# A change to a kernel

A Trainium2 kernel in raw Bass. Each change is traced through the code before it is run; then its result is given, and at the end why.

## The inputs

From the reference program:

~~~python
kernel_name = 'mk_macaron_d1_jaxref_r8_7b21a2'
_drawn_inputs = setup_inputs
def setup_inputs(seed: int=0):
    np.random.seed(seed)
    _w = jnp.asarray
    def _L0_attn_setup():
        import jax, jax.numpy as jnp
        import numpy as np
        HIDDEN = 256
        N_HEADS = 16
        N_KV_HEADS = 4
        HEAD_DIM = 128
        THETA = 10000.0
        MASK_NEG = -2.3819763e+38
        def apply_rotary_emb(x, theta=THETA):
            B, S, H, D = x.shape
            half = D // 2
            freqs = 1.0 / theta ** (jnp.arange(0, D, 2, dtype=jnp.float32) / D)
            ang = jnp.arange(S, dtype=jnp.float32)[:, None] * freqs[None, :]
            cos = jnp.cos(ang)[None, :, None, :]
            sin = jnp.sin(ang)[None, :, None, :]
            xf = x.astype(jnp.float32)
            x1, x2 = (xf[..., :half], xf[..., half:])
            real = x1 * cos - x2 * sin
            imag = x1 * sin + x2 * cos
            return jnp.concatenate([real, imag], axis=-1).astype(x.dtype)
        key = jax.random.key(seed)
        k1, k2, k3 = jax.random.split(key, 3)
        B, S = (2, 256)
        lim_qkv = 1.0 / np.sqrt(HIDDEN)
        lim_o = 1.0 / np.sqrt(N_HEADS * HEAD_DIM)
        x = jax.random.normal(k1, (B, S, HIDDEN), dtype=jnp.float32)
        Wqkv = jax.random.uniform(k2, (HIDDEN, (N_HEADS + 2 * N_KV_HEADS) * HEAD_DIM), minval=-lim_qkv, maxval=lim_qkv, dtype=jnp.float32)
        Wo = jax.random.uniform(k3, (N_HEADS * HEAD_DIM, HIDDEN), minval=-lim_o, maxval=lim_o, dtype=jnp.float32)
        return {'x': x, 'Wqkv': Wqkv, 'Wo': Wo}
    _L0_attn_in = _L0_attn_setup()
    def _L0_ffn_setup():
        import jax, jax.numpy as jnp
        import numpy as np
        B, T, D, F, E, K = (2, 128, 256, 96, 16, 2)
        key = jax.random.key(seed)
        k0, k1, k2, k3, k4 = jax.random.split(key, 5)
        scale = 0.02
        return {'x': jax.random.normal(k0, (B, T, D), dtype=jnp.float32), 'router_w': jax.random.normal(k1, (D, E), dtype=jnp.float32) * scale, 'gate_w': jax.random.normal(k2, (E, D, F), dtype=jnp.float32) * scale, 'up_w': jax.random.normal(k3, (E, D, F), dtype=jnp.float32) * scale, 'down_w': jax.random.normal(k4, (E, F, D), dtype=jnp.float32) * scale}
    _L0_ffn_in = _L0_ffn_setup()
    _d = {'L0_attn_x': _L0_attn_in['x'], 'L0_attn_Wqkv': _L0_attn_in['Wqkv'], 'L0_attn_Wo': _L0_attn_in['Wo'], 'L0_ffn_router_w': _L0_ffn_in['router_w'], 'L0_ffn_gate_w': _L0_ffn_in['gate_w'], 'L0_ffn_up_w': _L0_ffn_in['up_w'], 'L0_ffn_down_w': _L0_ffn_in['down_w']}
    _x0 = _d['L0_attn_x']
    _d['L0_attn_x'] = jax.random.normal(jax.random.fold_in(jax.random.key(seed), 1), (4, 512, 256), dtype=_x0.dtype)
    del _x0
    return _d
def setup_inputs(seed=0):
    import zlib
    import numpy as np
    out = dict(_drawn_inputs(seed))
    spreads = {}
    factors = {'L0_ffn_router_w': 8.0,
     'L0_ffn_gate_w': 7.789,
     'L0_ffn_up_w': 7.719,
     'L0_ffn_down_w': 7.69}
    for name, (base, spread) in spreads.items():
        noise = np.random.default_rng([zlib.crc32(name.encode()), seed]).standard_normal(out[name].shape)
        drawn = base * np.exp(spread * noise) if base else spread * noise
        out[name] = jnp.asarray(drawn.astype(out[name].dtype))
    for name, factor in factors.items():
        out[name] = (out[name] * factor).astype(out[name].dtype)
    return out
~~~

## The kernel

This version passes the check below. Parts that the changes do not touch are left out, as marked.

~~~python
from contextlib import ExitStack
import concourse.bass as bass
import numpy as np
from concourse import mybir
F32 = mybir.dt.float32
# ... lines 6 to 11 stand in the diff
P = 128
EPS = 1e-5
TOP = 3.4028234e38
class Pool:
    def __init__(self, z, p, n, b0, b1, tiles, halves):
        self.p, self.n, self.b0, self.b1, self.tiles, self.halves = p, n, b0, b1, tiles, halves
        self.nt = (b1 - b0) * z.T
        self.t0 = b0 * z.T
        self.nh = self.nt // 2
        self.pairs = 2 * self.nt * P
        self.tokens = n * z.N + self.t0
        self.ns = z.E - 1 + -(-(2 * self.nt * P - (z.E - 1)) // P)
        self.end = tiles + self.ns
class Sizes:
    def __init__(self, x, wqkv, wo, router, gate):
        self.B, self.S, self.D = x
        self.E, _, self.F = gate
        self.T = self.S // P
# ... lines 30 to 33 left out
        self.N = self.B * self.T
# ... lines 35 to 41 left out
def program(nc, A, z, ctx):
    B, S, D, E, F, T, K, G, KV, N = z.B, z.S, z.D, z.E, z.F, z.T, z.K, z.G, z.KV, z.N
    pools = []
    for n, b0, b1 in ((0, 0, 1), (0, 1, B), (1, 0, B - 1), (1, B - 1, B)):
        before = pools[-1] if pools else None
        pools.append(Pool(z, len(pools), n, b0, b1, before.end if before else 0,
                          before.halves + before.nh if before else 0))
    MT = max(q.nt for q in pools)
    NFIRST = pools[1].end
    def sb(name, shape, dt, at=ctx):
        return at.enter_context(nc.sbuf_tensor("sb_" + name, shape, dt))
    def sem(name):
        return ctx.enter_context(nc.semaphore(name))
# ... lines 55 to 59 left out
    def routing(at, name):
        nt = MT if name == "C" else N
        return {
            "L": sb("L" + name, [P, MT * E], F32, at),
            "cf": sb("cf" + name, [P, K * E + E + 1], F32, at),
            "stats": sb("fstats" + name, [P, nt, 6], F32, at),
            "mv": sb("fmv" + name, [P, 5, nt], F32, at),
            "rs": sb("frs" + name, [P, 4, nt], F32, at),
            "lm": sb("lm" + name, [P, 5 if name == "C" else 7, MT], F32, at),
# ... lines 69 to 71 left out
            "lg": sb("lg" + name, [P, 3, MT * E], F32, at),
            "mb": sb("mb" + name, [P, 2, MT * E], BF16, at),
            "cb": sb("cb" + name, [P, 2 * P + MT * E + T * E], BF16, at),
            "ex": sb("ex" + name, [P, 7, E], F32, at),
            "exi": sb("exi" + name, [P, 2, E], I32, at),
            "pf": sb("pf" + name, [P, 2, MT], F32, at),
# ... lines 78 to 80 left out
    RW = D + 1
    with ExitStack() as own:
        sb("wF_below", [P, 40, 512], F32, own)
        lxC = sb("lxC", [P, 1, 512], F32, own)
        C = routing(own, "C")
# ... lines 86 to 93 left out
    wgt = sb("wgt", [P, N], F32)
# ... lines 95 to 100 left out
    mv = sb("mv", [P, 5, T], F32)
    rs = sb("rs", [P, 4, T], F32)
# ... lines 103 to 117 left out
    rinv = sb("rinv", [P, 4, G], F32)
    ps = ctx.enter_context(nc.psum_tensor("ps", [P, 8, 512], F32))
    xs = [nc.dram_tensor(f"xs{n}", (pools[n].pairs + P, RW), F32) for n in range(2)]
# ... lines 121 to 126 stand in the diff
    zero_set = sem("zero_set")
    zero_out = [sem(f"zero_out{n}") for n in range(2)]
    w_hi = sem("w_hi")
# ... lines 130 to 136 left out
    stat_step = sem("stat_step")
# ... lines 138 to 140 left out
    xn_done = [sem(f"xn_done{p}") for p in range(4)]
# ... lines 142 to 144 left out
    logit_done = sem("logit_done")
    lcopy_done = sem("lcopy_done")
    gap_done = sem("gap_done")
# ... lines 148 to 151 left out
    to_done = sem("to_done")
# ... lines 153 to 155 left out
    weight_done = sem("weight_done")
    first_in = [sem(f"first_in{r}") for r in range(FR)]
    second_set = sem("second_set")
    scattered = [sem(f"scattered{p}") for p in range(4)]
    xg_in = [sem(f"xg_in{r}") for r in range(XR)]
    xt_ps = sem("xt_ps")
# ... lines 162 to 168 left out
    y_evac = sem("y_evac")
    y_out = [sem(f"y_out{r}") for r in range(RING)]
    acc_in = [sem(f"acc_in{t}") for t in range(N)]
# ... lines 172 to 198 left out
    SBANK, TBANK, OBANK, WBANK, JBANK = 0, 3, 5, 6, 7
# ... lines 200 to 210 left out
    KCOL, VCOL, VALUES = G, G + 1, G + 2
# ... lines 212 to 254 left out
    def group_order(engine, g, table=None, first=False):
# ... lines 256 to 327 left out
        at = (col % 2) * D + k * P
# ... lines 329 to 331 left out
        at = (hq % 2) * D
# ... lines 333 to 335 left out
        at = (EVEN, ODD)[n] + 3
# ... lines 337 to 352 left out
    def tile_at(q, s):
# ... lines 354 to 356 left out
        flat, base = ((wF_flat, 20 * 512), (wA_flat, 27 * 512))[q.n]
        return flat[:, base + r * RW:base + (r + 1) * RW]
    def rows_of(q):
        if q.p == 2:
            return rowC[:]
        flat, at = (wF_flat, 24 * 512 + q.t0 * RW) if q.n == 0 else (wA_flat, 24 * 512)
        return flat[:, at:at + q.nt * RW].rearrange("p (j c) -> p j c", c=RW)
    def row(q, j):
        return rows_of(q)[:, j, 0:D]
    def a0_row(t):
        return xf[:].rearrange("p k s -> p (k s)")[:, t * D:(t + 1) * D]
# ... lines 368 to 380 stand in the diff
        return per_token(q, "lm", (5 if q.p == 0 else 3) + i)
    def onehot(q, i):
# ... lines 383 to 389 stand in the diff
    def upper(q):
        return ROUTE[q.p]["cb"][:, 0:P]
    def ones(q):
        return ROUTE[q.p]["cb"][:, P:2 * P]
    def resets(q):
        at = 2 * P if q.nt == MT else 2 * P + MT * E
        return ROUTE[q.p]["cb"][:, at:at + q.nt * E]
    def lx(q, h):
# ... lines 398 to 416 stand in the diff
        return ps[:, rank_bank(q), 2 * MT * E:2 * MT * E + E]
    def copies(q, h):
        return (1, 2, 3 + h, 3 + pools[2].nh)[q.p]
    def x_at(s):
        return ps[:, XBANKS[s % 2], 0:K * P]
# ... lines 422 to 438 left out
    def spread(items, extra, start=0.0, end=1.0):
        items = list(items)
        L = len(items)
        at = [int(L * (start + (end - start) * j / max(len(extra), 1))) for j in range(len(extra))]
# ... lines 443 to 448 left out
    def turn_of(engine, b):
# ... lines 450 to 468 left out
                    items = spread(items, [("power", 0, 2 * B)], 0.8, 0.85)
            out += items
# ... lines 471 to 477 stand in the diff
        "act": {0: [(0, 0.4, range(0, 8))], 1: [(0.13, 0.28, range(12, 16))]},
        "dve": {0: [(0.73, 0.74, range(0, 2)), (0.87, 0.89, range(2, 4)), (0.92, 0.98, range(4, 6))], 1: [(0.48, 0.86, range(12, 19))], 2: [(0.17, 0.51, range(20, 23))]},
# ... lines 480 to 495 left out
    def third_bank(h):
        g, i, j = LOGIT_AFTER[h]
        return TBANK + (tiles_before(g * T + i) + j + 1) % 2
# ... lines 499 to 501 left out
    def third_pool(engine, g, items):
        due = [(int(len(items) * (start + (end - start) * j / len(steps))), n)
               for start, end, steps in SHARES[engine].get(g, []) for j, n in enumerate(steps)]
        out, after = [], AFTER[engine].get(g, {})
        for at, (what, k, n) in enumerate(items):
            out += [("third", 0, step) for place, step in due if place == at]
            out.append((what, k, n))
            step = after.get(f"{what},{k - (g or KV) * T},{n}")
# ... lines 510 to 519 left out
    def steps(n):
        first, second = pools[2 * n:2 * n + 2]
# ... lines 522 to 529 left out
        at = 36 * 512 + (s % RING) * D
# ... lines 531 to 573 left out
    def _(sp):
        def router_constants(q):
            sp.dma_start(ROUTE[q.p]["cf"][:], A["cf"]).then_inc(cf_in, 16)
        def rank_constants(q):
            sp.dma_start(ROUTE[q.p]["cb"][:], A["cb"]).then_inc(cb_in, 16)
# ... lines 579 to 653 left out
    def _(act):
# ... lines 655 to 663 left out
        def normalise(q, j):
            mv_q, rs_q = ROUTE[q.p]["mv"][:, 4], ROUTE[q.p]["rs"][:, 1]
            t = q.t0 + j
            if q.p < 2:
                act.wait_ge(ln_done, 1)
                at = t
            elif j < early.shape[2]:
                act.wait_ge(ln_done, 1 + j // T + 1)
                mv_q, rs_q, at = early[:, 0], early[:, 1], j
            else:
                act.wait_ge(ln_done, B)
                at = j - early.shape[2]
            if q.p == 2:
                act.wait_ge(proj_done, projected(0 if j < EARLY_ROWS else 1))
            nc.scalar.activation(row(q, j), x[:, t // T, t % T], ACT.Identity, bias=mv_q[:, at:at + 1],
                                 scale=rs_q[:, at:at + 1]).then_inc(xn_done[q.p], 1)
        def lx_copy(q, h):
            at = q.halves + h
            act.wait_ge(lt_done, at + 1)
            if at >= 2:
                act.wait_ge(logit_done, at if q.p == 2 else at - 1)
            nc.scalar.activation(lx(q, h), ps[:, lx_bank(q, h)], ACT.Copy).then_inc(lx_done, 1)
# ... lines 686 to 734 left out
        def ax_part(b, kk, n):
            act.wait_ge(proj_done, n + 1)
            nc.scalar.activation(xh_at(kk), ps[:, JBANK], ACT.Copy).then_inc(proj_act, 1)
        def task(b, k, col, counts=None):
            c = counts_of(b, k, col, counts)
            bank = bank_of_task(k, c)
# ... lines 741 to 744 left out
            if col == VCOL:
                act.wait_ge(rope_sum, c[1] - slot_left(col))
                nc.scalar.activation(ropeB[:, rope_slot(col)], ps[:, bank], ACT.Copy).then_inc(proj_act, 1)
                return
            if col == VALUES:
                if k >= 0:
                    act.wait_ge(pv_done, b * PB + max(tiles_before(g * T - T), 1))
                nc.scalar.activation(v_at(g, 0), ps[:, bank], ACT.Copy).then_inc(proj_act, 1)
# ... lines 753 to 760 left out
            nc.scalar.activation(ropeB[HP:P, slot], ps[0:HP, bank], ACT.Copy, scale=scale).then_inc(proj_act, 1)
        def rope_hi(b, k, col, counts=None):
# ... lines 763 to 768 left out
            first, dst, part = (first_k(g), k_at(g, 0), slice(0, S)) if col == KCOL else \
# ... lines 770 to 772 left out
        def exp(b, k, h):
# ... lines 774 to 776 left out
            own = prob[k % 2][:, h, 0:(i + 1) * P]
            nc.scalar.activation(own, own, ACT.Exp, scale=-1.0, bias=nmax[:, k % 2, h:h + 1],
                                 accum_out=ssum[:, k % 2, h:h + 1]).then_inc(exp_done, 1)
        def pt_his(b, k, j):
# ... lines 781 to 785 left out
            nc.scalar.activation(pT_at(tb, 0), ps[:, TBANK + tb % 2], ACT.Copy).then_inc(pt_hi, 1)
        def a_his(b, k):
# ... lines 788 to 790 left out
            nc.scalar.activation(a_at(k, 0), ps[:, OBANK], ACT.Copy).then_inc(a_hi, 1)
# ... lines 792 to 819 left out
        for h in range(pools[0].nh):
            lx_copy(pools[0], h)
        for j in range(4):
            normalise(pools[1], j)
        gap_tanh(pools[0])
# ... lines 825 to 834 stand in the diff
        for b in range(B - 1):
            do(b, turn_of("act", b))
        do(B - 1, tail_of("act"))
        experts(1)
    @block.vector
    def _(dve):
        def link(ins):
            ins.then_inc(stat_step, 1)
            chain["n"] += 1
            dve.wait_ge(stat_step, chain["n"])
        def step(ins):
            ins.then_inc(stat_step, 1)
            chain["n"] += 1
        def settle():
            dve.wait_ge(stat_step, chain["n"])
# ... lines 850 to 860 left out
        def rsqrt_start(m, q):
            v, y = q[:, 0], q[:, 1]
            settle()
            nc.vector.scalar_tensor_tensor(q[:, 0], m[:, 3], 1.0 / D, m[:, 4], ALU.mult, ALU.add).then_inc(var_done, 1)
            chain["norms"] += 1
        def rsqrt_step(q):
            v, y, a, b2 = q[:, 0], q[:, 1], q[:, 2], q[:, 3]
            dve.wait_ge(power_done, chain["norms"])
            link(nc.vector.tensor_tensor(a, y, y, ALU.mult))
            link(nc.vector.scalar_tensor_tensor(b2, a, -0.5, v, ALU.mult, ALU.mult))
            link(nc.vector.scalar_tensor_tensor(y, b2, 1.5, y, ALU.add, ALU.mult))
        def normalise(b, t0, done):
            for t in (t0, t0 + 1):
# ... lines 874 to 883 stand in the diff
            nc.vector.scalar_tensor_tensor(m[:, 4], m[:, 0], -1.0, q[:, 1], ALU.mult, ALU.mult).then_inc(ln_done, 1)
        def rows(q, first, last):
            r = ROUTE[q.p]
            if q.p == 3:
# ... lines 888 to 935 stand in the diff
        def places(q, part):
            r = ROUTE[q.p]
            te, end, base, scratch, count, first, back = (r["ex"][:, i] for i in range(7))
            place = r["L"][:, 0:q.nt * E]
            if part == 0:
# ... lines 941 to 943 left out
                link(nc.vector.tensor_tensor(first, end, count, ALU.subtract))
            elif part == 1:
                nc.vector.scalar_tensor_tensor(
                    place.rearrange("p (e t) -> p e t", e=E),
                    first.rearrange("p (e o) -> p e o", o=1).broadcast_to([P, E, q.nt]), 1.0,
                    ranks_at(q).rearrange("p (e t) -> p e t", e=E), ALU.mult, ALU.add).then_inc(rank_read, 1)
# ... lines 950 to 970 stand in the diff
                link(nc.vector.scalar_tensor_tensor(r["cnt"][:, 1:2], slot_index(q), float(P), r["cnt"][:, 1:2], ALU.mult,
# ... lines 972 to 985 stand in the diff
            tanh = gap(q, 1)
            step(nc.vector.tensor_scalar(row_weights(q), tanh, 0.25, 0.25, ALU.mult, ALU.add))
            nc.vector.tensor_scalar(wgt[:, q.t0:q.t0 + q.nt], tanh, -0.25, 0.25, ALU.mult, ALU.add)\
              .then_inc(weight_done, 1)
            settle()
        def weights_low(u):
            hi, rest, raw = unit(u)
            dve.wait_ge(w_hi, u + 1)
            nc.vector.tensor_tensor(rest, raw, hi.bitcast(F32), ALU.subtract).then_inc(w_lo, 1)
        def h(s):
            dve.wait_ge(silu_done, s + 1)
            nc.vector.tensor_tensor(sg[:, s % 2], sg[:, s % 2], gu_ps(s)[:, F:2 * F], ALU.mult).then_inc(h_done, 1)
        def evacuate(q, s):
# ... lines 999 to 1001 left out
            nc.vector.tensor_scalar(yo(s), y_at(s), tile_at(q, s)[:, D:D + 1], None, ALU.mult).then_inc(y_evac, 1)
        def first_norm(i):
# ... lines 1004 to 1011 left out
            if i in (21, 22):
                for t in range(2 * (i - 21), 2 * (i - 20)):
                    ins = nc.vector.tensor_scalar(a0_row(t), x[:, 0, t], mv[:, 0, t:t + 1], rs[:, 1, t:t + 1],
                                                  ALU.subtract, ALU.mult)
                ins.then_inc(axn_done, 1)
# ... lines 1017 to 1030 left out
        def last_pool(i):
# ... lines 1032 to 1038 left out
            elif i == 3:
                rsqrt_start(m, s)
                rsqrt_step(s)
# ... lines 1042 to 1048 stand in the diff
            elif i == 18:
                shares(q)
                places(q, 0)
            elif 19 <= i < 23:
                places(q, i - 18)
        def experts(n):
            for q, i, at in steps(n):
# ... lines 1056 to 1062 left out
                    x_add(B - 1, UB - 1, 3)
                    dve.wait_ge(xadd_done, G * UB * B)
                if has_tile(n, at - 2):
# ... lines 1066 to 1073 stand in the diff
                elif q.p == 2:
                    last_pool(i)
                elif q.p == 3 and ADD_FROM <= i:
                    gather_add(i - ADD_FROM)
        def gather_add(j):
# ... lines 1079 to 1083 left out
            nc.vector.tensor_tensor(xs_t, xs_t, gathered(j), ALU.add).then_inc(gadd_done, 1)
        def third(n):
# ... lines 1086 to 1113 left out
        def early_norm(b, n):
# ... lines 1115 to 1125 left out
            else:
                own = slice(b * T, (b + 1) * T)
                nc.vector.scalar_tensor_tensor(early[:, 0, own], mv[:, 0], -1.0, rs[:, 1], ALU.mult, ALU.mult)
                nc.vector.tensor_copy(early[:, 1, own], rs[:, 1]).then_inc(ln_done, 1)
        def task(b, k, col, counts=None):
            c = counts_of(b, k, col, counts)
            g = k // T + 1
            bank = bank_of_task(k, c)
# ... lines 1134 to 1138 left out
            if col == VALUES:
                dve.wait_ge(proj_act, c[0] + 1)
                nc.vector.tensor_tensor(v_at(g, 1), ps[:, bank], v_at(g, 0).bitcast(F32), ALU.subtract).then_inc(proj_dve, 1)
# ... lines 1142 to 1146 left out
            nc.vector.scalar_tensor_tensor(xf[:, rope_slot(col)], ps[:, bank], 1.0 if col == KCOL else SCALE, cos[:],
                                           ALU.mult, ALU.mult).then_inc(proj_dve, 1)
# ... lines 1149 to 1154 left out
        def maximum(b, k, h):
# ... lines 1156 to 1164 left out
            parts = added.shape[1]
# ... lines 1166 to 1169 left out
        def pt_los(b, k, j):
# ... lines 1171 to 1173 left out
            nc.vector.tensor_tensor(pT_at(tb, 1), ps[:, TBANK + tb % 2], pT_at(tb, 0).bitcast(F32), ALU.subtract).then_inc(pt_lo, 1)
# ... lines 1175 to 1179 left out
        def a_los(b, k):
            dve.wait_ge(a_hi, b * UB + k + 1)
            nc.vector.tensor_tensor(a_at(k, 1), ps[:, OBANK], a_at(k, 0).bitcast(F32), ALU.subtract).then_inc(a_lo, 1)
        def x_add(b, k, h):
# ... lines 1184 to 1190 left out
            nc.vector.scalar_tensor_tensor(x[:, b, i], ps[:, wo_bank(b, k, h // 2), at:at + D], rinv[:, k % 4, h:h + 1],
                                           x[:, b, i], ALU.mult, ALU.add).then_inc(xadd_done, 1)
# ... lines 1193 to 1229 left out
        def sort_norm(q):
# ... lines 1231 to 1237 left out
            if q.p == 0:
                rsqrt_step(s)
                rows(q, 0, T)
        def second_norm():
            m, s = (O[name][:, :, T:N] for name in ("mv", "rs"))
            rsqrt_step(s)
# ... lines 1244 to 1259 stand in the diff
            places(pools[1], part)
        experts(0)
        do(0, head_of("dve"))
# ... lines 1263 to 1269 left out
    def _(pool):
        def power(n, r):
            pool.wait_ge(var_done, n + 1)
            nc.gpsimd.tensor_tensor(r[:, 1], r[:, 0], exponent[:, 0:r.shape[2]], ALU.pow).then_inc(power_done, 1)
        def place_of(q, k, t):
# ... lines 1275 to 1289 stand in the diff
                nc.gpsimd.indirect_dma_start(out=xs[q.p][:], out_offset=place_of(q, 0, n), in_=rows_of(q)[:, n],
# ... lines 1291 to 1301 stand in the diff
            if j == gathers_of(q)[0]:
                pool.wait_ge(pos_done, q.p + 1)
                for r in range(RING):
                    pool.wait_ge(y_out[r], stored(last_in(r, q.end)))
            where = bass.IndirectOffsetOnAxis(ap=pos[:, k, t:t + 1], axis=0)
            if n == 1:
                if q.p == 2:
                    pool.wait_ge(y_evac, pools[3].tiles + min(j + 1, pools[3].ns - 1))
                if j >= GR:
                    pool.wait_ge(gadd_done, j - GR + 1)
                nc.gpsimd.indirect_dma_start(out=gathered(j), out_offset=None, in_=ys[q.p][:],
                                             in_offset=where).then_inc(gat_in[j % GR], 16)
# ... lines 1314 to 1316 left out
            nc.gpsimd.indirect_dma_start(out=x[:, t // T, t % T], out_offset=None, in_=ys[q.p][:], in_offset=where,
                                         compute_op=ALU.add).then_inc(acc_in[t], 16)
        def rope(b, k, col, counts=None):
# ... lines 1320 to 1324 left out
            nc.gpsimd.tensor_tensor(ropeB[:, slot], ropeB[:, slot], sin[:], ALU.mult).then_inc(rope_mul, 1)
            pool.wait_ge(rope_mul, c[1] + 1)
            pool.wait_ge(proj_dve, c[2] + 1)
            nc.gpsimd.tensor_tensor(xf[:, slot], xf[:, slot], ropeB[:, slot], ALU.add).then_inc(rope_sum, 1)
# ... lines 1329 to 1336 left out
        def do(b, items):
            for what, k, n in items:
# ... lines 1339 to 1346 left out
                elif what == "third":
                    scatter(pools[2], n)
        nc.gpsimd.memset(exponent[:], -0.5).then_inc(exponent_set, 1)
        pool.wait_ge(exponent_set, 1)
# ... lines 1351 to 1358 stand in the diff
        pool.wait_ge(tab_in, 32)
        for r in range(G + 1):
            rope(0, -1, FIRST[r], counts=first_counts(r))
# ... lines 1362 to 1372 left out
    def _(pe):
        def mm(out, lhsT, rhs, start, stop):
            return nc.tensor.matmul(out, lhsT, rhs, start=start, stop=stop)
# ... lines 1376 to 1382 stand in the diff
                pe.wait_ge(lx_done, at)
            elif at >= 2:
                pe.wait_ge(lx_done, at - 1)
            for t in range(2):
                for k in range(K):
                    ins = nc.tensor.transpose(ps[:, lx_bank(q, h), (t * K + k) * P:(t * K + k + 1) * P],
                                              row(q, 2 * h + t)[:, k * P:(k + 1) * P], ident[:])
            ins.then_inc(lt_done, 1)
        def logits(q, h):
# ... lines 1392 to 1395 left out
            for t in range(2):
                for k in range(K):
                    columns = router_w(q, k).rearrange("p (o e) -> p o e", o=1).broadcast_to([P, P // E, E])
                    ins = mm(logits_of(q, h, t), lx(q, h)[:, (t * K + k) * P:(t * K + k + 1) * P], columns,
                             k == 0, k == K - 1)
            ins.then_inc(logit_done, 1)
            if q.p == 2:
                third["logits"] = copies(q, h)
        def ranks(q):
# ... lines 1405 to 1414 left out
            mm(counts_at(q), ones(q), by_tile[:, :, q.nt - 1], True, True).then_inc(rank_done, 1)
        def expert_of(q, s):
            return nc.values_load(tab[s:s + 1, q.p:q.p + 1], engines=[mybir.EngineType.PE], min_val=0, max_val=E - 1,
                                  skip_runtime_bounds_check_because="the table holds the least of E - 1 and a count")
        def tile_transposes(q, s):
            pe.wait_ge(xg_in[s % XR], loaded(s))
            for k in range(K):
                ins = nc.tensor.transpose(x_at(s)[:, k * P:(k + 1) * P], tile_at(q, s)[:, k * P:(k + 1) * P], ident[:])
# ... lines 1423 to 1429 stand in the diff
                         k == 0, k == K - 1)
            ins.then_inc(gu_done, 1)
        def h_transpose(s):
            pe.wait_ge(h_done, s + 1)
            nc.tensor.transpose(h_at(s), sg[:, s % 2], ident[:]).then_inc(ht_ps, 1)
        def down(q, s, e):
# ... lines 1436 to 1438 left out
            if s >= 1:
                pe.wait_ge(y_evac, s)
            mm(y_at(s), hT[0:F, s % 2], dn_w(q.n, e * D, D), True, True).then_inc(y_ps, 1)
        def beside(q, i):
            if q.p == 1 and i - q.ns in BESIDE["pe"]:
                do(0, BESIDE["pe"][i - q.ns])
            elif q.p == 1 and i == 23:
                pe.wait_ge(axn_done, 2)
                for kk in range(K):
                    for t in range(T):
                        ins = nc.tensor.transpose(ps[:, A0BANKS[kk], t * P:(t + 1) * P],
                                                  a0_row(t)[:, kk * P:(kk + 1) * P], ident[:])
                ins.then_inc(a0T_done, 1)
# ... lines 1452 to 1494 left out
        def ax_transposes(b, kk, c):
# ... lines 1496 to 1498 left out
            for t in range(T):
                ins = nc.tensor.transpose(ps[:, JBANK, t * P:(t + 1) * P], work[:, t * D + kk * P:t * D + (kk + 1) * P], ident[:])
            ins.then_inc(proj_done, 1)
        def task(b, k, col, counts=None):
# ... lines 1503 to 1506 left out
            bank = bank_of_task(k, c)
            g = (k // T + 1) % KV
            if col == VALUES:
                pe.wait_ge(proj_act, c[0])
                for t in range(T):
                    ins = nc.tensor.transpose(ps[:, bank, t * P:(t + 1) * P], ropeB[:, rope_slot(VCOL), t * P:(t + 1) * P],
                                              ident[:])
            else:
                o = ps[:, bank]
                for kk in range(K):
                    mm(o, qkv_w(g, col, kk, 0), xh_at(kk), kk == 0, False)
                    mm(o, qkv_w(g, col, kk, 1), xh_at(kk), False, False)
                    ins = mm(o, qkv_w(g, col, kk, 0), xl_at(kk), False, kk == K - 1)
            ins.then_inc(proj_done, 1)
# ... lines 1521 to 1537 left out
        def prob_transposes(b, k, j):
# ... lines 1539 to 1541 left out
            if third["logits"]:
                pe.wait_ge(lcopy_done, third["logits"])
            if third["ranks"]:
                pe.wait_ge(rank_read, third["ranks"])
            for h in range(G):
                if j == 0:
                    pe.wait_ge(exp_done, b * UB * G + k * G + h + 1)
                ins = nc.tensor.transpose(ps[:, TBANK + tb % 2, h * P:(h + 1) * P], prob[k % 2][:, h, j * P:(j + 1) * P],
                                          ident[:])
            ins.then_inc(pt_done, 1)
# ... lines 1552 to 1566 left out
        def project(b, k, half):
            g = (k // T) % KV
            pe.wait_ge(a_lo, b * UB + k + 1)
            if b == 0 and k == 0 and half == 0:
                pe.wait_ge(y_evac, NFIRST)
# ... lines 1572 to 1580 left out
            for h in (2 * half, 2 * half + 1):
                o = ps[:, wo_bank(b, k, half), (h % 2) * D:(h % 2) * D + D]
                rows = slice(h * P, (h + 1) * P)
                mm(o, a_at(k, 0)[:, rows], wo_w(g, h, 0), True, False)
                mm(o, a_at(k, 0)[:, rows], wo_w(g, h, 1), False, False)
                ins = mm(o, a_at(k, 1)[:, rows], wo_w(g, h, 0), False, True)
            ins.then_inc(wo_done, 1)
# ... lines 1588 to 1629 left out
def layouts(L0_attn_x, L0_attn_Wqkv, L0_attn_Wo, L0_ffn_router_w, L0_ffn_gate_w, L0_ffn_up_w, L0_ffn_down_w):
# ... lines 1631 to 1635 left out
    B, S, D, T, K, H, KV, G, E, F, N = z.B, z.S, z.D, z.T, z.K, z.H, z.KV, z.G, z.E, z.F, z.N
# ... lines 1637 to 1641 left out
    half = P // 2
    freqs = (f(1.0) / f(10000.0) ** (np.arange(0, P, 2, dtype=f) / f(P))).astype(f)
    ang = np.arange(S, dtype=f)[None, :] * freqs[:, None]
# ... lines 1645 to 1658 stand in the diff
                  .reshape(P, 2, 2 * P).astype(bf),
        "cos": np.concatenate([np.cos(ang), np.cos(ang)]).astype(f),
        "sin": np.concatenate([-np.sin(ang), np.sin(ang)]).astype(f),
# ... lines 1662 to 1674 left out
~~~

## The check

Each version is built for the chip and then run in the instruction-level simulator with its race detector on. The run must end, and the outputs must be finite and agree with the reference within bounds. A version can fail by a data race, a semaphore race, a deadlock, NaN or inf, wrong values, a read of memory that it has not written, or a refusal by the build. The simulator fills memory that was never written with NaN and refuses most reads of bytes that still belong to an earlier tile.

## Change 1, to the kernel above

~~~diff
--- before.py
+++ after.py
@@ -6,6 +6,7 @@
 F32R = mybir.dt.float32r
 BF16 = mybir.dt.bfloat16
 I32 = mybir.dt.int32
+U32 = mybir.dt.uint32
 ALU = mybir.AluOpType
 ACT = mybir.ActivationFunctionType
 AX_X = mybir.AxisListType.X
@@ -121,6 +122,7 @@
     xs += [xs[1], xs[0]]
     ys = [nc.dram_tensor(f"ys{q.p}", (q.ns * P, D), F32) for q in pools]
     RING, XR, FR, GR = 8, 10, 4, 16
+    PART_ROWS = [q.nt // 2 for q in pools[0:2] for _ in range(2)]
     w_in = [sem(f"w_in{n}") for n in range(2)]
     raw_in = [sem(f"raw_in{u}") for u in range(z.UA)]
     x_in = [sem(f"x_in{b}") for b in range(B)]
@@ -368,13 +370,22 @@
     def zeros():
         return wA_flat[:, 24 * 512:24 * 512 + RW]
     ROUTE = [O, O, C, O]
+    def logit_row(q, t):
+        if q.p == 2:
+            return ROUTE[q.p]["L"][:, t * E:(t + 1) * E]
+        return ps[:, logit_bank(q, t // 2), t * E:(t + 1) * E]
+    def top_value(q, t):
+        return ROUTE[q.p]["lg"][:, 0, 8 * t:8 * t + 8]
+    def top_index(q, t):
+        return ROUTE[q.p]["lg"][:, 0, 8 * MT + 8 * t:8 * MT + 8 * t + 8].bitcast(U32)
+    def value_of(q, k):
+        return ROUTE[q.p]["lg"][:, 0, 0:8 * q.nt].rearrange("p (t c) -> p t c", c=8)[:, :, k]
+    def index_of(q, k):
+        return ROUTE[q.p]["lg"][:, 0, 8 * MT:8 * MT + 8 * q.nt].bitcast(U32).rearrange("p (t c) -> p t c", c=8)[:, :, k]
     def plane(q, i):
-        flat = ROUTE[q.p]["L"][:] if i == 0 else ROUTE[q.p]["lg"][:, i - 1]
-        return flat[:, span(q)[0] * E:span(q)[1] * E].rearrange("p (t e) -> p t e", e=E)
+        return ROUTE[q.p]["lg"][:, i - 1, 0:q.nt * E].rearrange("p (e t) -> p e t", e=E)
     def per_token(q, name, i):
-        return ROUTE[q.p][name][:, i, span(q)[0]:span(q)[1]]
-    def span(q):
-        return 0, q.nt
+        return ROUTE[q.p][name][:, i, 0:q.nt]
     def row_weights(q):
         return rows_of(q)[:, :, D:D + 1].rearrange("p j o -> p (j o)")
     def gap(q, i):
@@ -383,7 +394,7 @@
         return ROUTE[q.p]["mb"][:, i, 0:q.nt * E]
     def router_w(q, k):
         return ROUTE[q.p]["cf"][:, k * E:(k + 1) * E]
-    def falling(q):
+    def rising(q):
         return ROUTE[q.p]["cf"][:, K * E:(K + 1) * E]
     def slot_index(q):
         return ROUTE[q.p]["cf"][:, (K + 1) * E:(K + 1) * E + 1]
@@ -398,19 +409,20 @@
         return lxC[:, 0] if q.p == 2 else wF_raw[:, 34 + (q.halves + h) % 2]
     XBANKS, GUBANKS, HBANK, YBANK, LXBANKS, A0BANKS = (0, 1), (3, 4), 2, 6, (7, 6), (JBANK, OBANK)
     LOGBANKS = (2, 5, None, 5)
+    FIRST_HALVES, ACT_ROWS = 4, 8
     def rank_bank(q):
         return third_bank(RANKS) if q.p == 2 else LOGBANKS[q.p]
     def lx_bank(q, h):
         return LXBANKS[(q.halves + h) % 2] if q.n == 0 else third_bank(h) if q.p == 2 else JBANK
-    def logits_at(q, h, halves=1):
+    def logit_bank(q, h):
         if q.p == 2:
-            return ps[:, third_bank(h), 0:2 * E]
-        bank = GUBANKS[1] if q.p == 1 else LOGBANKS[q.p]
-        return ps[:, bank, 2 * h * E:2 * (h + halves) * E]
+            return third_bank(h)
+        return GUBANKS[h < FIRST_HALVES] if q.p == 1 else LOGBANKS[q.p]
+    def logits_at(q, h):
+        return ps[:, logit_bank(q, h), 0:2 * E]
     def logits_of(q, h, t):
-        bank = third_bank(h) if q.p == 2 else GUBANKS[1] if q.p == 1 else LOGBANKS[q.p]
         at = t * E if q.p == 2 else (2 * h + t) * E
-        return ps[:, bank, at:at + P].rearrange("p (o e) -> p o e", e=E)
+        return ps[:, logit_bank(q, h), at:at + P].rearrange("p (o e) -> p o e", e=E)
     def ranks_at(q):
         return ps[:, rank_bank(q), MT * E:MT * E + q.nt * E]
     def counts_at(q):
@@ -471,7 +483,6 @@
         return out
     SECOND = 3
     RESULTS_LEFT = 20
-    LEAD, PACED = 9, 13
     EARLY_ROWS = 8
     SHARES = {
         "pe": {},
@@ -825,10 +836,11 @@
         lx_copy(pools[1], 0)
         for j in (4, 5):
             normalise(pools[1], j)
-        for h in range(1, pools[1].nh):
+        lx_copy(pools[1], 1)
+        for j in (6, 7):
+            normalise(pools[1], j)
+        for h in range(2, pools[1].nh):
             lx_copy(pools[1], h)
-            for j in range(2 * h + 4, min(2 * h + 6, pools[1].nt)):
-                normalise(pools[1], j)
         gap_tanh(pools[1])
         experts(0)
         do(0, head_of("act"))
@@ -874,10 +886,6 @@
                 ins = nc.vector.tensor_scalar(work[:, t * D:(t + 1) * D], x[:, b, t], mv[:, 0, t:t + 1], rs[:, 1, t:t + 1],
                                               ALU.subtract, ALU.mult)
             ins.then_inc(done, 1)
-        def over_e(a):
-            return a.rearrange("p (t o) -> p t o", o=1).broadcast_to([P, N, E])
-        def over_t(a):
-            return a.rearrange("p (e o) -> p e o", o=1).broadcast_to([P, E, N])
         def turned(a):
             return a.rearrange("p e t -> p t e")
         def rsqrt_end(m, q):
@@ -888,48 +896,49 @@
                 dve.wait_ge(wo_done, (G // 2) * B * UB)
             for j in range(first, last):
                 t = q.t0 + j
-                nc.vector.tensor_scalar(row(q, j), x[:, t // T, t % T], r["mv"][:, 0, j:j + 1], r["rs"][:, 1, j:j + 1],
-                                        ALU.subtract, ALU.mult).then_inc(xn_done[q.p], 1)
+                at = t if q.p == 1 else j
+                nc.vector.tensor_scalar(row(q, j), x[:, t // T, t % T], r["mv"][:, 0, at:at + 1], r["rs"][:, 1, at:at + 1],
+                                        ALU.subtract, ALU.mult).then_inc(xn_done[0 if q.p == 1 else q.p], 1)
         def lcopy(q, h):
-            halves = 1 if q.p == 2 else q.nh
-            dve.wait_ge(logit_done, q.halves + h + halves)
-            nc.vector.tensor_copy(ROUTE[q.p]["L"][:, 2 * h * E:2 * (h + halves) * E], logits_at(q, h, halves))\
-              .then_inc(lcopy_done, 1)
-        def over_e(q, a):
-            return a.rearrange("p (t o) -> p t o", o=1).broadcast_to([P, a.shape[1], E])
-        def pick_top(q, m):
-            link(nc.vector.tensor_reduce(per_token(q, "lm", m), plane(q, 0), AX_X, ALU.max))
-            link(nc.vector.tensor_tensor(plane(q, 1), plane(q, 0), over_e(q, per_token(q, "lm", m)), ALU.is_ge))
-        def pick_first(q):
-            rev = falling(q).rearrange("p (o e) -> p o e", o=1).broadcast_to([P, plane(q, 1).shape[1], E])
-            link(nc.vector.tensor_tensor(plane(q, 1), plane(q, 1), rev, ALU.mult))
-            link(nc.vector.tensor_reduce(per_token(q, "lm", 2), plane(q, 1), AX_X, ALU.max))
-        def pick_out(q, k):
-            link(nc.vector.tensor_tensor(plane(q, 2 + k), plane(q, 1), over_e(q, per_token(q, "lm", 2)), ALU.is_ge))
+            dve.wait_ge(logit_done, q.halves + h + 1)
+            nc.vector.tensor_copy(ROUTE[q.p]["L"][:, 2 * h * E:2 * (h + 1) * E], logits_at(q, h)).then_inc(lcopy_done, 1)
+        def find_top(q, first, last):
+            if q.p == 2:
+                dve.wait_ge(lcopy_done, copies(q, last // 2 - 1))
+            else:
+                dve.wait_ge(logit_done, q.halves + (last // 2 if q.p == 1 else q.nh))
+            for t in range(first, last):
+                step(nc.vector.max(top_value(q, t), logit_row(q, t)))
+            settle()
+            for t in range(first, last):
+                ins = nc.vector.max_index(top_index(q, t), top_value(q, t), logit_row(q, t))
+                if q.p != 2 and t == q.nt - 1:
+                    ins.then_inc(lcopy_done, 1)
+                    dve.wait_ge(lcopy_done, copies(q, 0))
+                else:
+                    step(ins)
+        def pick(q, k):
+            a = rising(q).rearrange("p (e o) -> p e o", o=1).broadcast_to([P, E, q.nt])
+            b = index_of(q, k).rearrange("p (o t) -> p o t", o=1).broadcast_to([P, E, q.nt])
+            step(nc.vector.tensor_tensor(plane(q, 2 + k), a, b, ALU.is_equal))
         def route(q, part):
-            if part == 0:
-                dve.wait_ge(lcopy_done, copies(q, span(q)[1] // 2 - 1))
+            if part < 3:
+                third = -(-q.nt // 6) * 2
+                find_top(q, min(part * third, q.nt), min((part + 1) * third, q.nt))
+            elif part == 3:
+                settle()
+                nc.vector.tensor_tensor(gap(q, 0), value_of(q, 1), value_of(q, 0), ALU.subtract).then_inc(gap_done, 1)
+            elif part == 4:
                 dve.wait_ge(cf_in, 16 * (1 if q.p < 2 else q.p))
-                pick_top(q, 0)
-            elif part == 1:
-                pick_first(q)
-            elif part == 2:
-                pick_out(q, 0)
-                link(nc.vector.scalar_tensor_tensor(plane(q, 0), plane(q, 2), -3.0e38, plane(q, 0), ALU.mult, ALU.add))
-            elif part == 3:
-                pick_top(q, 1)
-            elif part == 4:
-                pick_first(q)
+                pick(q, 0)
             elif part == 5:
-                pick_out(q, 1)
-                ins = nc.vector.tensor_tensor(gap(q, 0), per_token(q, "lm", 1), per_token(q, "lm", 0), ALU.subtract)
-                if span(q)[1] == q.nt:
-                    ins.then_inc(gap_done, 1)
+                pick(q, 1)
             else:
                 if q.p == 1:
                     dve.wait_ge(rank_done, 1)
                 dve.wait_ge(cb_in, 16 * (1 if q.p < 2 else q.p))
-                link(nc.vector.tensor_tensor(onehot(q, 0).rearrange("p (e t) -> p t e", e=E), plane(q, 2), plane(q, 3),
+                settle()
+                link(nc.vector.tensor_tensor(onehot(q, 0).rearrange("p (e t) -> p e t", e=E), plane(q, 2), plane(q, 3),
                                              ALU.add))
                 nc.vector.tensor_tensor_scan(onehot(q, 1), resets(q), onehot(q, 0), 0.0, ALU.mult, ALU.add)\
                   .then_inc(onehot_done, 1)
@@ -950,21 +959,32 @@
                 dve.wait_ge(rank_read, q.p + 1)
             elif part == 2:
                 for k in range(2):
-                    link(nc.vector.tensor_tensor(plane(q, 1), plane(q, 2 + k), place.rearrange("p (e t) -> p t e", e=E),
+                    link(nc.vector.tensor_tensor(plane(q, 1), plane(q, 2 + k), place.rearrange("p (e t) -> p e t", e=E),
                                                  ALU.mult))
-                    link(nc.vector.tensor_reduce(per_token(q, "pf", k), plane(q, 1), AX_X, ALU.add))
+                    link(nc.vector.tensor_reduce(per_token(q, "pf", k), turned(plane(q, 1)), AX_X, ALU.add))
                 at = 0 if q.p == 2 else q.t0
                 nc.vector.tensor_copy(r["to"][:, :, at:at + q.nt], r["pf"][:, :, 0:q.nt]).then_inc(to_done, 1)
             elif part == 3:
+                for piece in range(3):
+                    tables(q, piece)
+            else:
+                for k in range(2):
+                    move(q, k)
+        def tables(q, piece):
+            r = ROUTE[q.p]
+            te, end, base, scratch, count, first, back = (r["ex"][:, i] for i in range(7))
+            if piece == 0:
                 link(nc.vector.tensor_scalar(r["exi"][:, 0], count, float(P - 1), None, ALU.add))
                 link(nc.vector.tensor_scalar(r["exi"][:, 1], r["exi"][:, 0], 7, None, ALU.logical_shift_right))
                 link(nc.vector.tensor_copy(te, r["exi"][:, 1]))
                 link(nc.vector.tensor_tensor_scan(end, te, te, 0.0, ALU.add, ALU.max))
+            elif piece == 1:
                 link(nc.vector.tensor_tensor(base, end, te, ALU.subtract))
                 link(nc.vector.tensor_scalar(scratch, end, slot_index(q), None, ALU.is_le))
                 link(nc.vector.tensor_reduce(r["cnt"][:, 0:1], scratch, AX_X, ALU.add))
                 nc.vector.tensor_scalar(tab[:, q.p:q.p + 1], r["cnt"][:, 0:1], float(E - 1), None, ALU.min)\
                   .then_inc(tab_done, 1)
+            else:
                 link(nc.vector.scalar_tensor_tensor(back, base, -float(P), first, ALU.mult, ALU.add))
                 link(nc.vector.scalar_tensor_tensor(scratch, base, slot_index(q), back, ALU.is_le, ALU.mult))
                 link(nc.vector.tensor_reduce(r["cnt"][:, 1:2], scratch, AX_X, ALU.min))
@@ -972,14 +992,14 @@
                                                     ALU.add))
                 nc.vector.tensor_scalar(begin[:, q.p:q.p + 1], r["cnt"][:, 1:2], float(q.pairs), None, ALU.min)\
                   .then_inc(begin_done, 1)
-            else:
-                for k in range(2):
-                    moved = per_token(q, "lm", 2)
-                    link(nc.vector.tensor_tensor(plane(q, 1), plane(q, 2 + k),
-                                                 back.rearrange("p (o e) -> p o e", o=1).broadcast_to([P, q.nt, E]),
-                                                 ALU.mult))
-                    link(nc.vector.tensor_reduce(moved, plane(q, 1), AX_X, ALU.add))
-                    link(nc.vector.tensor_tensor(r["pf"][:, k, 0:q.nt], r["pf"][:, k, 0:q.nt], moved, ALU.subtract))
+        def move(q, k):
+            r = ROUTE[q.p]
+            back, moved = r["ex"][:, 6], per_token(q, "lm", 2)
+            link(nc.vector.tensor_tensor(plane(q, 1), plane(q, 2 + k),
+                                         back.rearrange("p (e o) -> p e o", o=1).broadcast_to([P, E, q.nt]), ALU.mult))
+            link(nc.vector.tensor_reduce(moved, turned(plane(q, 1)), AX_X, ALU.add))
+            link(nc.vector.tensor_tensor(r["pf"][:, k, 0:q.nt], r["pf"][:, k, 0:q.nt], moved, ALU.subtract))
+            if k == 1:
                 nc.vector.tensor_copy(pos[:, :, q.t0:q.t0 + q.nt], r["pf"][:, :, 0:q.nt]).then_inc(pos_done, 1)
         def shares(q):
             dve.wait_ge(gtanh_done, q.p + 1)
@@ -1042,7 +1062,6 @@
             elif i in (4, 5):
                 rows(q, 2 * (i - 4), 2 * (i - 3))
             elif i == 10:
-                lcopy(q, 0)
                 route(q, 0)
             elif 11 <= i < 17:
                 route(q, i - 10)
@@ -1066,8 +1085,10 @@
                     evacuate(pool_of(at - 2), at - 2)
                 if n == 0 and split_at(at - 1) is not None:
                     weights_low(split_at(at - 1))
-                if q.p == 0 and i in (2, 4):
-                    places(pools[1], 3 + (i == 4))
+                if q.p == 0 and i in (3, 5, 7):
+                    tables(pools[1], (i - 3) // 2)
+                elif q.p == 0 and i in (9, 11):
+                    move(pools[1], (i - 9) // 2)
                 if q.p == 1:
                     first_norm(i)
                     do(0, BESIDE["dve"].get(i - q.ns, []))
@@ -1244,16 +1265,21 @@
             rsqrt_end(m, s)
         sort_norm(pools[0])
         sort_norm(pools[1])
-        lcopy(pools[0], 0)
-        for part in range(7):
-            if part == 3:
-                second_norm()
+        route(pools[0], 0)
+        route(pools[0], 1)
+        route(pools[0], 3)
+        second_norm()
+        for part in (4, 5, 6):
             route(pools[0], part)
         shares(pools[0])
-        for part in range(5):
+        for part in range(3):
             places(pools[0], part)
-        lcopy(pools[1], 0)
-        for part in range(7):
+        rows(pools[1], ACT_ROWS, pools[1].nt)
+        for part in (3, 4):
+            places(pools[0], part)
+        find_top(pools[1], 0, 2 * FIRST_HALVES)
+        find_top(pools[1], 2 * FIRST_HALVES, pools[1].nt)
+        for part in (3, 4, 5, 6):
             route(pools[1], part)
         shares(pools[1])
         for part in range(3):
@@ -1275,15 +1301,12 @@
             t += 0 if q.p == 2 else q.t0
             return bass.IndirectOffsetOnAxis(ap=ROUTE[q.p]["to"][:, k, t:t + 1], axis=0)
         def scatter(q, n):
-            at = q.tokens + n
+            at = q.tokens - N + n
             if n == 0:
                 pool.wait_ge(weight_done, q.p + 1)
                 pool.wait_ge(to_done, q.p + 1)
-                if q.n == 1:
-                    pool.wait_ge(xt_ps, NFIRST)
+                pool.wait_ge(xt_ps, NFIRST)
                 pool.wait_ge(xn_done[q.p], q.nt)
-            if q.p == 1 and 2 * n > LEAD:
-                pool.wait_ge(y_evac, min(2 * n - LEAD, PACED))
             if q.p == 3 and n > 0:
                 pool.wait_ge(y_evac, q.tiles - RESULTS_LEFT + n)
             if n < q.nt:
@@ -1291,11 +1314,31 @@
                                              in_offset=None).then_inc(first_in[at % FR], 16)
             if n >= SECOND:
                 t, was = n - SECOND, at - SECOND
-                pool.wait_ge(first_in[was % FR], 16 * (was // FR + 1))
+                pool.wait_ge(first_in[was % FR], 16 * (PART_ROWS[was % FR] + was // FR + 1))
                 nc.gpsimd.tensor_copy(rows_of(q)[:, t, D:D + 1], wgt[:, q.t0 + t:q.t0 + t + 1]).then_inc(second_set, 1)
-                pool.wait_ge(second_set, was + 1)
+                pool.wait_ge(second_set, len(PART_ROWS) + was + 1)
                 nc.gpsimd.indirect_dma_start(out=xs[q.p][:], out_offset=place_of(q, 1, t), in_=rows_of(q)[:, t],
                                              in_offset=None).then_inc(scattered[q.p], 16)
+        def scatter_parts(q):
+            parts = (range(0, q.nt // 2), range(q.nt // 2, q.nt))
+            pool.wait_ge(to_done, q.p + 1)
+            pool.wait_ge(weight_done, q.p + 1)
+            for part, rows in enumerate(parts):
+                for t in rows:
+                    if q.p == 1 and t >= ACT_ROWS:
+                        pool.wait_ge(xn_done[0], pools[0].nt + t - ACT_ROWS + 1)
+                    else:
+                        pool.wait_ge(xn_done[q.p], t + 1)
+                    nc.gpsimd.indirect_dma_start(out=xs[q.p][:], out_offset=place_of(q, 0, t), in_=rows_of(q)[:, t],
+                                                 in_offset=None).then_inc(first_in[2 * q.p + part], 16)
+            for part, rows in enumerate(parts):
+                pool.wait_ge(first_in[2 * q.p + part], 16 * len(rows))
+                own = slice(rows.start, rows.stop)
+                nc.gpsimd.tensor_copy(row_weights(q)[:, own], wgt[:, q.t0 + rows.start:q.t0 + rows.stop]).then_inc(second_set, 1)
+                pool.wait_ge(second_set, 2 * q.p + part + 1)
+                for t in rows:
+                    nc.gpsimd.indirect_dma_start(out=xs[q.p][:], out_offset=place_of(q, 1, t), in_=rows_of(q)[:, t],
+                                                 in_offset=None).then_inc(scattered[q.p], 16)
         def gather(n, j):
             t, k = pair(n, j)
             q = next(q for q in pools if q.n == n and j in gathers_of(q))
@@ -1351,8 +1394,7 @@
         power(*NORMS[0])
         power(*NORMS[1])
         for q in pools[0:2]:
-            for n in range(q.nt + SECOND):
-                scatter(q, n)
+            scatter_parts(q)
         for j in gathers_of(pools[0]):
             gather(0, j)
         power(*NORMS[2])
@@ -1376,7 +1418,10 @@
         third = {"logits": 0, "ranks": 0}
         def logit_transposes(q, h):
             at = q.halves + h
-            pe.wait_ge(xn_done[q.p], 2 * h + 2)
+            if q.p == 1 and 2 * h >= ACT_ROWS:
+                pe.wait_ge(xn_done[0], pools[0].nt + 2 * h + 2 - ACT_ROWS)
+            else:
+                pe.wait_ge(xn_done[q.p], 2 * h + 2)
             if q.p == 2:
                 pe.wait_ge(pt_lo, third_tile(h))
             elif q.p == 3:
@@ -1423,7 +1468,7 @@
             ins.then_inc(xt_ps, 1)
         def gate_up(q, s, e):
             pe.wait_ge(xt_done, s + 1)
-            if s == 1:
+            if s == 0:
                 pe.wait_ge(lcopy_done, copies(pools[1], 0))
             for k in range(K):
                 ins = mm(gu_ps(s)[:, 0:2 * F], xT[:, s % 2, k * P:(k + 1) * P], gu_w(q.n, e * z.GU + k * 2 * F, 2 * F),
@@ -1645,14 +1690,14 @@
     long, short = np.ones((P, E, (B - 1) * T), f), np.ones((P, E, T), f)
     long[:, :, 0] = short[:, :, 0] = 0
     router = rw.reshape(K, P, E).transpose(1, 0, 2).reshape(P, K * E)
-    falling = np.tile(np.arange(E, 0, -1, dtype=f), (P, 1))
+    rising = np.tile(np.arange(E, dtype=f), (P, 1))
     triangle, ones = np.triu(np.ones((P, P), f), k=1), np.ones((P, P), f)
     return z, {
         "x": np.ascontiguousarray(x.reshape(B, T, P, D).transpose(0, 2, 1, 3)),
         "wgu": np.ascontiguousarray(gu),
         "wdn": np.ascontiguousarray(dw.transpose(1, 0, 2).reshape(F, E * D)),
         "wattn": np.ascontiguousarray(np.concatenate([qkv, won])),
-        "cf": np.concatenate([router, falling, np.arange(P, dtype=f)[:, None]], axis=1),
+        "cf": np.concatenate([router, rising, np.arange(P, dtype=f)[:, None]], axis=1),
         "cb": np.concatenate([triangle, ones, long.reshape(P, -1), short.reshape(P, -1)], axis=1).astype(bf),
         "ident": np.eye(P, dtype=f),
         "mask": np.concatenate([np.zeros((P, 3 * P), f), np.triu(np.full((P, P), 2.3819763e38, f), k=1)], 1)
~~~

### Trace

1. Hunks in order, with B=4, T=4, N=16, E=16, K=2, nt = 4, 12, 12, 4, MT=12, halves = 0, 2, 8, 14.
- `U32`; `PART_ROWS` = [2, 2, 6, 6].
- `logit_row` reads PSUM except for pool 2; top-8 values and indices go in `lg[:, 0]`; `plane` becomes (e t).
- `falling` becomes `rising`.
- `logit_bank`: pool 1 splits over `GUBANKS`.
- `LEAD`, `PACED` removed.
- ScalarE normalises pool 1 rows 0..7 only.
- `rows` for pool 1 on VectorE, counting on `xn_done[0]`; `find_top`, `pick`, new `route`.
- `places` split into `tables`, `move`.
- `lcopy` dropped for pools 0, 1, 3; VectorE order changed.
- `scatter` rebased; `scatter_parts` added (`first_in`, `second_set`, `scattered`).
- PE waits on `xn_done[0]`; `gate_up` waits at `s == 0`.
- Host table `rising`.

2. Layout. Values take words 0..95 and indices 96..191 of `lg[:, 0]`, which holds 192. `pick` writes `plane(q, 2)`, `plane(q, 3)`, that is `lg[:, 1]`, `lg[:, 2]`. `plane(q, 1)` overwrites `lg[:, 0]` only in `places` part 2 and `move`, after the gap and picks. `logit_row` for token t reads columns t·16, equal to `(2 * h + t) * E` in `logits_of`; the last wide write of pool 1 ends at 176+128 = 304 ≤ 512. Bounds hold.

3. Part coverage. For nt=4, `third` = ceil(4/6)·2 = 2: parts 0, 1 cover tokens 0..3. Pool 0 skips part 2. Pool 3 runs parts 1..6 for i = 11..16, so part 2 is `find_top(q, 4, 4)`: one wait and `settle()`, no instruction. For nt=12, `third` = 4; pool 2 waits `copies` = 3+1, 3+3, 3+5 = 4, 6, 8. `lcopy_done` counts: pool 0 gives 1, pool 1 gives 2, six copies give 3..8, pool 3 gives 9 = 3 + nh. These match `copies`. Where `third(n)` places the parts relative to the copies is left out.

4. Banks of pool 1. `GUBANKS[h < 4]`: halves 0..3 go to bank 4, halves 4, 5 to bank 3. Does VectorE read a bank while PE writes it? `find_top(pools[1], 0, 8)` waits `logit_done` ≥ 2+4 = 6, after the last bank 4 write; the h=3, t=1 spill (112..240) stays in bank 4. The second call waits 2+6 = 8. Pools 0 and 3 wait for all halves (2 and 16). `gate_up(s=0)` writes a `GUBANKS` bank after `lcopy_done` ≥ 2, which rides on the last `max_index`; that instruction follows a `settle()` covering the bank 4 steps. Pool 0 ranks go to bank 2 and pool 3 ranks to bank 5 after `onehot_done`, behind the `settle()` in part 6. No collision appears.

5. Same-engine order on VectorE. The Trainium skill, "VectorE: DVE Perf Modes", warns that a read after a write on this engine needs a semaphore. `max` → `settle()` → `max_index`; part 3 settles before the gap; the last `max_index` is waited on through `lcopy_done` or, for pool 2, the settle in part 3. Picks are stepped and settled in part 6. `L` holds pool 2 logits until part 1 of `places`, long after the settles. The gap instruction reads `lg[:, 0]` and increments only `gap_done`; the later overwrite in `places` part 2 follows `shares`, which waits `gtanh_done`, raised by ScalarE after the gap. That chain orders it.

6. `xn_done[0]`. Pool 0 rows give 1..4, pool 1 rows 8..11 give 5..8, all from VectorE in queue order. PE at h=4 waits 4+8+2−8 = 6, at h=5 waits 8. GpSimd at t=8 waits 5, at t=11 waits 8. `xn_done[1]` reaches 8 from ScalarE; h=3 needs 8. `at = t` runs 12..15 in `O["mv"]`, written under `second_norm`. Does the read of `rs[:, 1]` follow its write? `rsqrt_step` links y. `rsqrt_end` writes only `m[:, 4]` in the printed line, and `rows` reads `mv[:, 0]`. Counts agree.

7. Deadlock at the start? VectorE `rows(pools[1], 8, 12)` comes after `places(pools[0], 0..2)`, which needs `rank_done` 1 from PE. If PE issued `logit_transposes(pools[1], 4)` before `ranks(pools[0])`, a cycle would close. The PE main order is left out. On ScalarE, `gap_tanh(pools[0])` precedes the pool 1 copies and needs only route parts 0, 1, 3, which need `logit_done` 2: no cycle in the printed lines.

8. `scatter_parts`. Pool 0 uses `first_in[0]`, `[1]` and waits 32 each; pool 1 uses `[2]`, `[3]` and waits 96 each. Each wait is the full total of what is in flight, which the Trainium skill, "DMA: Bandwidth & Descriptors", gives as the only value meaning all data landed. The weight copy for a part touches column D of rows whose first DMAs have finished. `second_set` waits 1, 2, 3, 4. `shares` writes `row_weights` before `weight_done`: `wgt` carries the increment, with the row-weights write one instruction earlier on the same in-order queue.

9. `scatter` for pools 2 and 3. tokens = 16 and 28, so `at` starts at 0 and 12. Pool 2, n=3: was=0, wait 16·(2+0+1) = 48 on `first_in[0]`, which holds 32 plus row 0. The next increment there is n=4, issued after the wait. n=5: was=2, 16·(6+1) = 112. n=14: was=11, 16·(6+2+1) = 144, from rows 3, 7, 11. Pool 3, n=3: was=12, 16·(2+3+1) = 96; n=6: was=15, 16·(6+3+1) = 160. `second_set` runs 4+was+1 = 5..20. Every target is exact.

10. Removed `y_evac` pacing for pool 1. It gated only when row DMAs issue; pool 1 rows in `wF_flat` and its buffer `xs[1]` differ from pool 0's, and the dropped waits protected no printed buffer. The gathers keep their `pos_done` and `y_out` waits.

11. `tables(pools[1])` at i = 3, 5, 7 and `move` at 9, 11. Pool 0 has ns = 15 + ceil((1024−15)/128) = 23 steps, so all occur. `O["ex"]` is shared: pool 0 finishes `move` before `places(pools[1], 0)` rewrites it. `tab_done` now arrives at i=5, `begin_done` at 7, `pos_done` at 11, ahead of tile 23. The consumers' placement is left out; a DMA queue blocking on `begin_done` 2 before loading pool 0 tile 7 would hang, and nothing printed shows that.

12. Values and legality. `max` gives descending values, so slot 0 and slot 1 are the top two and the gap keeps its sign. `rising` = 0..15 compares with a uint32 index, converted exactly to fp32. `max_index` has one PSUM input and one SBUF input; the Trainium skill, "PSUM — Partial Sum Buffer", allows one PSUM tensor input on VectorE. `onehot` is (e t) as `resets` expects, and `turned` reduces over e.

13. No fault follows from the printed lines. The open risks are the unseen PE order of step 7 and the builder's handling of mixed uint32/fp32 `is_equal`. The riskiest new access is VectorE reading logits from banks 4 and 3, closed by `dve.wait_ge(logit_done, q.halves + last // 2)` and `pe.wait_ge(lcopy_done, copies(pools[1], 0))` at `s == 0`. The version is expected to pass.

Verdict before the run: it passes the check (chance of passing: 66 in 100).

### Result

The version passed the check. It also gave the right result on a Trainium2 chip.

## Why change 1 passed

A near version failed with a data race:

~~~text
PsumBankConflict: PSUM bank conflict (core 0): DVE READ(ps) and the earlier PE WRITE(ps) both use PSUM bank 2, partitions 0-31, and nothing orders them: the earlier instruction is PE instruction #16 and engine DVE is only synchronized with PE instructions through #12.
Prior Instruction I-10032 :  PE Matmult out=[dt.float32@ps_set+1072:[[4096, 128], [1, 128]]] in=[dt.float32@sb_cfO_set+16:[[49, 128], [0, 8], [1, 16]], dt.float32@sb_wF_raw_set+18304:[[20480, 128], [1, 128]]] start_tensor_calc=False stop_tensor_calc=True tile_size=(128, 128) tile_position=(0, 0)  update:S[logit_done]++1
[cut]
~~~

From that version to this one:

~~~diff
--- before.py
+++ after.py
@@ -907,5 +907,5 @@
                 dve.wait_ge(lcopy_done, copies(q, last // 2 - 1))
             else:
-                dve.wait_ge(logit_done, q.halves + last // 2)
+                dve.wait_ge(logit_done, q.halves + (last // 2 if q.p == 1 else q.nh))
             for t in range(first, last):
                 step(nc.vector.max(top_value(q, t), logit_row(q, t)))
~~~

The easiest place to break is `find_top`, where VectorE now reads logits straight from PSUM. The rule is that two engines on one bank × quadrant at once collide, even on disjoint columns.

Pool 0 keeps both halves in bank 2 (`LOGBANKS`). The line `dve.wait_ge(logit_done, q.halves + (last // 2 if q.p == 1 else q.nh))` makes its first read wait for `logit_done` ≥ 2, after all logit writes to that bank.

The near version waits `q.halves + last // 2`, which is 1 for `find_top(q, 0, 2)`. Its message names the PE write at `ps_set+1072` = 2·512 + 48: bank 2, column (2·1+1)·16, the closing matmul of half 1, which raises `logit_done` to 2. The message has VectorE ordered only through PE instruction #12, four before this write. The second call, `find_top(q, 2, 4)`, already waits 2, so the read belongs to the first call: tokens 0 and 1, within columns 0..31. These bytes are disjoint from half 1's writes but lie in the same bank.

Pool 1 may keep `last // 2` because `logit_bank` splits it: halves 0..3 in bank 4 (wait 6), halves 4 and 5 in bank 3 (wait 8). Pool 3 in bank 5 waits 16; the shorter wait would be 15 (conflict there not run).

The trace in hindsight. The forecast was right. Step 4 decided it: "Pools 0 and 3 wait for all halves (2 and 16)".

Step 13 misquotes the guard as `q.halves + last // 2`, the near version's failing line. The printed line has `(last // 2 if q.p == 1 else q.nh)`; the two give the same waits, 6 and 8, for pool 1, but differ on the first call for pools 0 and 3. Step 7's "needs only route parts 0, 1, 3" omits that `gap_tanh(pools[0])` also queues behind `normalise(pools[1], j)`, which waits `ln_done` ≥ 1.

Step 6 says the `O["mv"]` entries are "written under `second_norm`". The printed `second_norm` writes only `rs` and `m[:, 4]`, and the write of `mv[:, 0]`, which `rows` reads, is not printed. Step 4's "after `onehot_done`" rests on lines of `ranks` that are left out. Steps 3, 7 and 11 rested on left-out orders, step 12 on assumed `max` ordering. The simulator and chip results settle those doubts and the uint32 `is_equal`.

To carry over. When a change drops a PSUM-to-SBUF copy and reads matmul results in place in parts, check for each part that its wait covers every PE write that can still land in that bank, not only the writes to the columns it reads.
